# A change to a kernel

A Trainium2 kernel in raw Bass. Each change is traced through the code before it is run; then its result is given, and at the end why.

## The inputs

From the reference program:

~~~python
kernel_name = 'mk_adaln_ffn_d1_seqx_r4_70ee34'
~~~

The reference program's inputs, by name, type and shape:

~~~text
x: float32 [64, 64, 512]
itok_B_0_7: int32 [64]
fside_8xS_0: float32 [8, 64]
L0_cond_weights: float32 [8, 64, 64]
L0_ffn_gate_weight: float32 [16, 512]
L0_ffn_expert_bias: float32 [16]
L0_ffn_gate_proj: float32 [16, 256, 512]
L0_ffn_up_proj: float32 [16, 256, 512]
L0_ffn_down_proj: float32 [16, 512, 256]
L0_ffn_shared_gate: float32 [256, 512]
L0_ffn_shared_up: float32 [256, 512]
L0_ffn_shared_down: float32 [512, 256]
~~~

## The kernel

This version passes the check below. Parts that the changes do not touch are left out, as marked.

~~~python
from contextlib import ExitStack
import concourse.bass as bass
from concourse import mybir
F32 = mybir.dt.float32
F32R = mybir.dt.float32r
F16 = mybir.dt.float16
I32 = mybir.dt.int32
U32 = mybir.dt.uint32
ALU = mybir.AluOpType
ACT = mybir.ActivationFunctionType
AX = mybir.AxisListType
P = 128
B, C, H = 64, 64, 512
N = B * C
NT = N // P
E, TOPK = 16, 4
NG, GS, TOPG = 4, 4, 2
SCALING = 2.5
I = 256
HK, IK = H // P, I // P
UP = HK * 2 * I
EW = UP + IK * H
BC = 16
NB = NT // BC
LEAD = 8
BE = BC * E
SPLITS = 3
NS = 8
NR = (N * TOPK + E * (P - 1)) // P
NRP = NR + NR % 2
RING = 8
# ... lines 32 to 35 left out
QUADS = 4
Q = P // QUADS
# ... lines 38 to 42 left out
PAD_SETS = 4
PADS = PAD_SETS * P
PIECES = 3
PW = EW // PIECES
LAST_PIECE = (2 * SPLITS - 1) * PIECES - 1
ENTRIES = 2
PAIRS = ENTRIES * TOPK
DUO = 2
ENTRY_RING = 4
X_CHUNK = 4
BIG = 3.0e38
ROUTE_STEPS = {0: ("groups",), 1: ("best_groups",), 2: ("top_experts",), 3: ("ties",), 4: ("counts",), 5: ("weights",),
               6: ("ranks",), 7: ("take_turns", "starts"), 8: ("slots", "keys"), 9: ("top_slots",), 10: ("places",),
               11: ("words",), 12: ("columns",), 13: ("tables",), 15: ("read_words",), 22: ("fill_idx",),
               24: ("read_sp_words",)}
# ... lines 58 to 71 stand in the diff
HIGHS = {18: (1, 0), 19: (1, 1), 20: (1, 2), 24: (2, 0), 28: (2, 1), 31: (2, 2)}
LOWS = {21: ((1, 0),), 23: ((1, 1),), 24: ((1, 2),), 26: ((2, 0),), 29: ((2, 1),), 31: ((2, 2),)}
RAW_LOADS = {15: 1, 16: 2, 23: 3, 31: 4}
# ... lines 75 to 84 stand in the diff
FIRST_GATHER = 20
GATHERS = {20: (0, 1), 21: (2, 3), 22: (4, 5), 23: (6, 7), 25: (8, 9), 26: (10, 11), 27: (12, 13)}
class Tile:
    def __init__(self, rnd, slot):
        self.rnd, self.slot = rnd, slot
    def __add__(self, d):
# ... lines 91 to 93 left out
def tile_at(n):
    return Tile(n // RING, n % RING)
def run_tiles(eng, first, head, rounds, tail, step, slot=None):
    for n in range(first, first + head):
        step(tile_at(n), n, n - first)
# ... lines 99 to 105 left out
    for n in range(start, start + tail):
        step(tile_at(n), n, n - start)
def build(nc, x, x_pairs, itok, fside, cond_w, gate_w, expert_bias, ffn_w, out):
    x_rows = x.rearrange("b c t -> (b c) t")
    h_rows = nc.dram_tensor("h_rows", [N + PADS, H + E], F32).ap()
    with ExitStack() as ctx:
# ... lines 112 to 118 left out
        before = sb("before", [P, P])
        ones = sb("ones", [P, P])
        key16 = sb("key16", [P, E])
        group_c = sb("group_c", [P, BC, NG])
        iota_tile = sb("iota_tile", [P, NRP])
        lane_q = sb("lane_q", [P, P, DUO], F16)
        tile_q = sb("tile_q", [P, NRP, DUO], F16)
        token_no = sb("token_no", [P, NT])
        warm = sb("warm", [P, 1])
        pad_rows = sb("pad_rows", [P, NRP])
# ... lines 129 to 135 left out
        gate_sb = sb("gate_sb", [P, HK * Q])
        logitsT = sb("logitsT", [P, P])
        ebias = sb("ebias", [P, E])
# ... lines 139 to 158 left out
        def home(flat, size):
            at = [0]
            def take(shape):
# ... lines 162 to 164 left out
                part = flat[0:shape[0], at[0]:at[0] + n]
                at[0] += n
                assert at[0] <= size
# ... lines 168 to 178 left out
        mask = in_raw([P, NB, LEAD + BC, E])
        masked = sb("masked", [P, BE])
        pair_sums = in_raw([P, BC * NG, 6])
        group_sum = sb("group_sum", [P, BC * NG])
        beats = sb("beats", [P, BC, NG * NG])
        group_up = sb("group_up", [P, BC, NG])
        group_down = sb("group_down", [P, BC, NG])
        top8 = sb("top8", [P, NT, 8])
        above = sb("above", [P, BE])
        ties = [sb(f"ties{k}", [P, BC, LEAD + E]) for k in range(3)]
        top_ties = sb("top_ties", [P, BC, TOPK])
        n_ties = sb("n_ties", [P, BC])
        cum_part = [in_raw([P, LEAD + BC, E]) for k in range(2)]
# ... lines 192 to 194 left out
        w_sum = sb("w_sum", [P, BC])
# ... lines 196 to 218 left out
        first = in_x([E, NRP])
# ... lines 220 to 222 left out
        prep_ends = in_x([E, NRP])
# ... lines 224 to 227 left out
        sp_rows = sb("sp_rows", [1, NRP])
        sp_pairs = sb("sp_pairs", [1, NRP // 2])
        sp_word = sb("sp_word", [1, NRP // SP_PACK], I32)
# ... lines 231 to 235 left out
        entry = sb("entry", [P, ENTRY_RING, PAIRS // DUO, NRP, DUO], F16)
# ... lines 237 to 242 left out
        psY = [ps(f"psY{i}") for i in range(2)]
        psH = ps("psH")
        psM = ps("psM")
        psLT, psL = psH[:, 2 * P:3 * P], psH[:, 3 * P:4 * P]
        consts = sem("consts")
        pool_step = sem("pool_step")
        small_loaded = sem("small_loaded")
# ... lines 250 to 256 left out
        high_ready = sem("high_ready")
        low_done = sem("low_done")
        x_in = [sem(f"x_in{s}") for s in range(X_PAIRS)]
        cond_w_ready = sem("cond_w_ready")
# ... lines 261 to 271 left out
        a_xT_ready = sem("a_xT_ready")
        logits_done = sem("logits_done")
        logitsT_ready = sem("logitsT_ready")
        logits_turned = sem("logits_turned")
        scored = sem("scored")
# ... lines 277 to 306 left out
        SMALL = 2 * 16
# ... lines 308 to 311 left out
        def split_slot(raw_piece, split_piece):
            at = split_piece * PW
            return (raw_w[:, bass.ds(raw_piece * PW, PW)], split_w[:, bass.ds(at, PW)],
                    split_w[:, bass.ds(at + EW, PW)])
        def first_piece(turn, j):
            return split_slot(turn % 2 * PIECES + j, turn * 2 * PIECES + j)
# ... lines 318 to 321 left out
        def load_pair(eng, m):
            at = m % X_PAIRS * 2
            eng.dma_start(x_ring[:, at:at + 2, :].rearrange("p s h -> p (s h)"), x_pairs[m]).then_inc(x_in[m % X_PAIRS], 16)
        def shared_tile(n):
            return (n - KEPT_IN_X) % NT
        def kept_xT(tile):
            if tile >= NT - KEPT_IN_X:
                return x_ring[:, tile % RING, :]
            at = (1 + tile // KEPT) * 2 * EW + KEPT_ORDER[tile % KEPT] * H
            return kept_w[:, at:at + H]
        def is_shared(n):
            return n is not None and n < NT
        def h_bank(n):
            return (psY if n // 2 % 2 == 0 else psGU)[n % 2]
        block = ctx.enter_context(nc.Block())
        @block.sync
        def _(sp):
# ... lines 339 to 350 stand in the diff
                    t = tile_at(n)
                    sp.wait_ge(h_ready, n + 1)
                    sp.dma_start(rows(t, h_rows), tok_ring[:, t.slot, 0:H]).then_inc(h_stored[t.slot], 16)
            def load_raw(turn, odd):
                expert = sp.value_load(order[0:1, bass.ds(turn, 1)], min_val=0, max_val=E - 1)
                sp.dma_start(raw_w[:, bass.ds(odd * EW, EW)],
                             ffn_w[bass.ds(expert, 1), :, :].rearrange("o p w -> (o p) w")
                             ).then_inc(raw_loaded, 16)
            def shuffle(t, n, w_slot, tiles):
                if n is None or n >= NT + RING:
                    sp.wait_ge(turned, t.done(tiles - NT - RING))
                    sp.sem_inc(sp_clear, 1)
                for k in range(tiles):
                    sp.wait_ge(gathered[t.slot + k], (t.rnd - (NT // RING - 1)) * 16)
                    sp.sem_inc(sp_clear, 1)
                duo = t.slot // DUO_TILES
                for quad in range(QUADS):
                    q = quad * Q
                    x_part = x_duo[q:q + Q, duo, :, 0:tiles, :]
                    sp.dma_start(x_part.rearrange("b j w e -> b (j w) e") if tiles == DUO_TILES else x_part[:, :, 0, :],
                                 tok_ring[:, t.slot:t.slot + tiles, quad * P:(quad + 1) * P]
                                 ).then_inc(shuffled[duo], 16)
                sp.dma_start(w_ring[:, w_slot:w_slot + tiles, :], tok_ring[:, t.slot:t.slot + tiles, H:H + E]
                             ).then_inc(shuffled[duo], 16)
            def shared_step(t, n):
                if n in RAW_LOADS:
                    turn = RAW_LOADS[n]
                    if turn == 1:
                        sp.wait_ge(order_ready, 1)
                    else:
                        sp.wait_ge(low_done, PIECES * (turn - 1))
                        sp.wait_ge(raw_loaded, 16 * (turn - 1))
                    load_raw(turn, turn % 2)
            kept = []
            def routed_step(t, n):
                k = t.slot % SP_PACK
                if k == 0:
                    kept[:] = [sp.value_load(sp_word[0:1, bass.ds(
                        t.rnd * (RING // SP_PACK) + (t.slot // SP_PACK - NT // SP_PACK), 1)])]
                word = (kept[0] >> (SP_BITS * k)) & ((1 << SP_BITS) - 1)
                with sp.If(word):
                    turn = (word >> 1).with_bounds(min_val=0, max_val=E)
                    with sp.If(turn):
                        sp.wait_ge(low_done, (turn + 1) * PIECES)
                        sp.sem_inc(sp_clear, 1)
                        sp.wait_ge(raw_loaded, (turn + 1) * 16)
                        sp.sem_inc(sp_clear, 1)
                        load_raw(turn + 2, turn & 1)
                    with sp.If(word & 1):
                        for d in range(1, YRING):
                            before_t = t + -d
                            sp.wait_ge(scattered[before_t.slot % YRING], (y_round(before_t) + 2) * 16)
                            sp.sem_inc(sp_clear, 1)
                    sp.sem_inc(sp_clear, 1)
                sp.wait_ge(y_ready, t.done(1))
                sp.sem_inc(scatter_ok, 1)
            def step(t, n, j):
                if t.slot % DUO_TILES == 0:
                    if n is None:
                        shuffle(t + SHUFFLE_AHEAD, None, (j + SHUFFLE_AHEAD) % WRING, DUO_TILES)
                    else:
                        spread_from = EARLY_AHEAD if n <= NT else SHUFFLE_AHEAD
                        spread_to = EARLY_AHEAD if n < NT else SHUFFLE_AHEAD
                        for m in range(n + spread_from, n + spread_to + 1, DUO_TILES):
                            if NT <= m <= LAST:
                                shuffle(tile_at(m), m, m % WRING, 1 if m == LAST else DUO_TILES)
                if is_shared(n):
                    shared_step(t, n)
                else:
                    if n == NT:
                        sp.wait_ge(sp_words_ready, 1)
                    routed_step(t, n)
            run_tiles(sp, *EARLY, step, SP_HEAD)
        @block.gpsimd
        def _(pool):
            count = [0]
            def link(ins):
                count[0] += 1
                ins.then_inc(pool_step, 1)
                pool.wait_ge(pool_step, count[0])
            pool.wait_ge(blank, 2)
            link(pool.affine_select(out=ident[:], in_=ident[:], compare_op=ALU.not_equal, fill=1.0,
                                    base=0, pattern=[[-1, P]], channel_multiplier=1))
            def iota(out_ap, pattern, base, per_partition):
                link(pool.iota(out_ap, pattern, base=base, channel_multiplier=per_partition,
# ... lines 436 to 452 stand in the diff
                pool.sem_inc(consts, 1)
            def clear_pads():
                for k in range(2):
                    pads = slice(N + k * (PADS // 2), N + (k + 1) * (PADS // 2))
                    pool.dma_start(h_rows[pads, :].rearrange("(s p) e -> p s e", p=P),
                                   zeros.unsqueeze(1).to_broadcast([P, PAD_SETS // 2, H + E])
                                   ).then_inc(scattered[2 * k], 16)
                    pool.dma_start(out[pads, :].rearrange("(s p) e -> p s e", p=P),
                                   zeros[:, 0:H].unsqueeze(1).to_broadcast([P, PAD_SETS // 2, H])
                                   ).then_inc(scattered[2 * k + 1], 16)
            pool.wait_ge(itok_loaded, 16)
            for m in range(N_PAIRS):
                for n, first, second in ((2 * m, 4 * m, 4 * m + 1), (2 * m + 1, 4 * m + 3, 4 * m + 2)):
                    subjects = [pool.value_load(itok_row[0:1, b:b + 1]) & (NS - 1) for b in (first, second)]
                    if n == 0:
                        pool.wait_ge(cond_loaded, 16)
                    elif m >= X_PAIRS:
                        pool.wait_ge(cond_done, 2 * (m + 1 - X_PAIRS))
                    for half, subject in enumerate(subjects):
# ... lines 472 to 480 stand in the diff
            clear_pads()
            def gather(r):
                if r >= RING:
                    pool.wait_ge(shuffled[r % RING // DUO_TILES], 16 * SPREADS * (r // RING))
                pool.indirect_dma_start(tok_ring[:, r % RING, :], None, h_rows[:, :],
# ... lines 486 to 491 left out
            for n in range(NT):
# ... lines 493 to 495 left out
                pool.dma_start(rows(tile_at(shared_tile(n)), out), y_ring[:, s, :], accum_op=ALU.add
                               ).then_inc(scattered[s], 16)
                if n == WEIGHTS_STORE:
                    pool.wait_ge(weights_ready, NB)
                    pool.dma_start(h_rows[0:N, H:H + E].rearrange("(c p) e -> p c e", p=P), weights_te[:]
# ... lines 501 to 521 left out
        def _(act):
# ... lines 523 to 528 left out
            act.activation(warm[:], ones[:, 0:1], ACT.Sigmoid)
# ... lines 530 to 534 left out
            def split_high(turn, j):
                raw, high, low = first_piece(turn, j)
                act.activation(high, raw, ACT.Copy).then_inc(high_ready, 1)
            def copy_xT(t, n):
                if n is not None and n <= 2:
                    act.wait_ge(a_xT_ready, NT if n == 2 else shared_tile(n) + 1)
                elif not is_shared(n):
# ... lines 542 to 544 left out
                xT = kept_xT(shared_tile(n)) if is_shared(n) else psT[t.slot % 2][:]
                act.activation(xT_hi[:, t.slot % 2, :], xT, ACT.Copy).then_inc(xhi_ready, 1)
            def copy_h(n):
                t = tile_at(n)
                act.wait_ge(cond_done, n + 1)
                if n >= RING:
                    act.wait_ge(h_stored[t.slot], t.rnd * 16)
                    act.wait_ge(a_xposed, n + 1 - RING)
                act.activation(tok_ring[:, t.slot, 0:H], h_bank(n)[:], ACT.Identity,
                               bias=bias_tok[:, n:n + 1]).then_inc(h_ready, 1)
            def keep_xT(n):
                if n == DVE_COPIES:
# ... lines 557 to 562 stand in the diff
            for m in range(N_PAIRS + 1):
                pair = (2 * m, 2 * m + 1)
                if m < N_PAIRS:
                    for n in pair:
                        copy_h(n)
                if 2 * m > DVE_COPIES:
# ... lines 569 to 580 stand in the diff
                    split_high(0, SHARED_HIGH[m])
                elif m == FIRST_X_COPY:
# ... lines 583 to 590 stand in the diff
                    act.wait_ge(down_done, t.done(-1))
                act.activation(hidT_hi[:, t.slot % 2, :], psH[:, 0:I], ACT.Copy).then_inc(hidhi_ready, 1)
            def copy_y(t, n):
                s = t.slot % YRING
                act.wait_ge(down_done, t.done(1))
                if n == 0:
# ... lines 597 to 599 left out
                act.activation(y_ring[:, s, :], psY[t.slot % 2][:], ACT.Copy).then_inc(y_ready, 1)
            def next_weights(t, word):
                turn = (word >> 8) & 31
                raw_piece, split_piece = word & 7, (word >> 3) & 31
                def piece(k):
                    raw, high, low = split_slot((raw_piece + k).with_bounds(min_val=0, max_val=2 * PIECES - 1),
                                                (split_piece + k).with_bounds(min_val=0, max_val=LAST_PIECE))
                    act.activation(high, raw, ACT.Copy).then_inc(high_ready, 1)
                with act.If(turn):
                    act.wait_ge(raw_loaded, turn * 16)
                    act.sem_inc(act_clear, 1)
                    piece(0)
                    more_pieces = word >> 13
                    with act.If(more_pieces):
                        act.wait_ge(down_done, t.done(-1))
                        piece(1)
                        with act.If(more_pieces >> 1):
                            piece(2)
                            act.sem_inc(act_clear, 1)
                        act.sem_inc(act_clear, 1)
                    act.sem_inc(act_clear, 1)
            def scale_lanes(g):
                act.wait_ge(places_ready, 2 * (g + 1))
                s = g % ENTRY_RING
                half = PAIRS // DUO // ENTRIES
                for k in range(ENTRIES):
                    lanes = lane1h[:, s, k * half:(k + 1) * half, :, :].rearrange("p d l q -> p (d l q)")
                    act.activation(lanes, lanes, ACT.Copy, scale=token_no[:, g * ENTRIES + k:g * ENTRIES + k + 1]
                                   ).then_inc(entry_ready, 1)
            def step(t, n, j):
# ... lines 630 to 648 left out
                elif n in HIGHS:
# ... lines 650 to 652 left out
                    act.wait_ge(xT_ready, KEPT_IN_X + (turn - 1) * KEPT + (j + 1) * (KEPT // PIECES))
# ... lines 654 to 656 left out
            act.activation(warm[:], ones[:, 0:1], ACT.Silu)
            run_tiles(act, *FFN, step, ACT_HEAD)
            copy_hidT(tile_at(LAST), LAST)
            act.wait_ge(y_ready, LAST - 1)
            for n in (LAST - 1, LAST):
                copy_y(tile_at(n), n)
        @block.tensor
        def _(pe):
            pe.wait_ge(blank, 2)
            for _ in range(WARM_UP):
                pe.matmul(psM[:, 0:P], ones[:], ones[:], start=True, stop=True)
            pe.wait_ge(consts, 1)
            def bias():
                pe.wait_ge(subj_ready, 1)
                subj = subj1h[:, :].rearrange("n (c two) -> n two c", two=2)
                for half in range(2):
                    mm = pe.matmul(psH[:, half * NT:(half + 1) * NT], fside2[:], subj[:, half, :],
                                   start=True, stop=True)
                mm.then_inc(bias_ps, 1)
            def transposes(dst, src, parts):
                for k in range(parts):
                    mm = pe.transpose(dst[:, k * P:(k + 1) * P], src[:, k * P:(k + 1) * P], ident[:])
                return mm
            def positions(b):
                if b == 0:
                    pe.wait_ge(consts, 2)
                pe.wait_ge(cum_ready, b + 1)
                if b > 0:
                    pe.wait_ge(pos_read, b)
                pe.matmul(psM[:, 0:BE], before[:], mask[:, b, LEAD:, :].rearrange("p c e -> p (c e)"), start=True, stop=False)
                mm = pe.matmul(psM[:, 0:BE], ones[:], cum[:, b * BC:(b + 1) * BC, :].rearrange("p c e -> p (c e)"),
                               start=False, stop=True)
                if b == NB - 1:
                    mm = pe.matmul(psM[:, BE:BE + E], ones[:], cum[:, NT, :], start=True, stop=True)
                mm.then_inc(pos_done, 1)
            def group_logits(g):
                pe.wait_ge(a_xT_ready, (g + 1) * LOGIT_TILES)
                if g > 0:
                    pe.wait_ge(scored, g)
                for k in range(HK):
                    for j in range(LOGIT_TILES):
                        mm = pe.matmul(psLT[j * Q:(j + 1) * Q, :], gate_sb[:, k * Q:(k + 1) * Q],
                                       kept_xT(g * LOGIT_TILES + j)[:, k * P:(k + 1) * P],
                                       start=(k == 0), stop=(k == HK - 1), tile_position=(0, j * Q))
                mm.then_inc(logits_done, 1)
            def turn_logits(g):
                pe.wait_ge(logitsT_ready, g + 1)
                if g > 0:
                    pe.wait_ge(scored, g)
                pe.transpose(psL, logitsT[:], ident[:]).then_inc(logits_turned, 1)
            def cond(m):
                at = m % X_PAIRS * 2
# ... lines 709 to 711 left out
                for k, (n, rows_at, cols_at) in enumerate(((2 * m, 0, 0), (2 * m, C, C), (2 * m + 1, 0, C), (2 * m + 1, C, 0))):
                    if m == 0:
                        pe.wait_ge(cond_w_ready, k + 1)
                    elif k == 0:
                        pe.wait_ge(cond_w_ready, 4 * (m + 1))
                    mm = pe.matmul(h_bank(n)[cols_at:cols_at + C, :], cw_ring[rows_at:rows_at + C, n % RING, 0:C],
                                   x_ring[rows_at:rows_at + C, at + n % 2, :], start=True, stop=True,
                                   tile_position=(rows_at, cols_at))
                    if k % 2 == 1:
                        mm.then_inc(cond_done, 1)
            def turn_h(n):
                pe.wait_ge(h_ready, n + 1)
# ... lines 724 to 757 stand in the diff
                    for k, (column, rows_e) in enumerate(terms):
                        mm = pe.matmul(psT[0][0:1, at:at + rows_e.shape[1]], column, rows_e[:, :],
                                       start=(k == 0), stop=(k == len(terms) - 1))
                    return mm
                def col(k):
                    return e_cols[:, k:k + 1]
# ... lines 764 to 768 left out
            def sp_table():
                pe.matmul(psT[1][0:1, 0:NRP], e_cols[:, USED:USED + 1], first[:], start=True, stop=False)
                pe.matmul(psT[1][0:1, 0:NRP], raw_col[:], prep_ends[:], start=False, stop=True
# ... lines 772 to 777 left out
            def weights(t, n):
# ... lines 779 to 781 left out
                at = pe.snap((word >> 6).with_bounds(min_val=0, max_val=SPLITS - 1) * (2 * EW))
                return lambda col: split_w[:, bass.ds(at + col, H)], word & 63
            def split_product(dst, high, low, slot, parts, w, col):
                for k in range(parts):
                    c = slice(k * P, (k + 1) * P)
                    for a, at in ((high, 0), (high, EW), (low, 0)):
                        mm = pe.matmul(dst, a[:, slot, c], w(at + col + k * H), start=(k == 0 and a is high and at == 0),
                                       stop=(k == parts - 1 and a is low))
                return mm
            def gate_up(t, n, w, needed):
                if needed is not None:
                    pe.wait_ge(low_done, needed)
# ... lines 794 to 796 left out
                split_product(psGU[t.slot % 2][:], xT_hi, xT_lo, t.slot % 2, HK, w, 0).then_inc(gu_done, 1)
            def down(t, n, w):
# ... lines 799 to 801 left out
                split_product(psY[t.slot % 2][:], hidT_hi, hidT_lo, t.slot % 2, IK, w, UP).then_inc(down_done, 1)
            def fill_slots(g):
# ... lines 804 to 807 left out
                for q in range(PAIRS):
                    d, half = q // DUO, q % DUO
                    mm = pe.matmul(psM[:, 0:NRP], lane1h[:, s, d, :, half], entry[:, s, d, :, half],
                                   start=(g == 0 and q == 0), stop=(g == N_GROUPS - 1 and q == PAIRS - 1),
                                   skip_group_check=True)
                mm.then_inc(table_done, 1)
            pe.wait_ge(h_ready, NT)
            pe.wait_ge(low_done, PIECES)
            kept = []
            def step(t, n, j):
                if j == 0:
                    kept.clear()
# ... lines 820 to 826 stand in the diff
                if n != 0:
                    xpose_hid(t + -1, None if n is None else n - 1)
                if n in PE_POS_FFN:
                    positions(PE_POS_FFN[n])
                elif n == PE_WORDS:
                    word_tables()
                elif n == PE_SP_WORDS:
# ... lines 834 to 841 left out
            xpose_hid(tile_at(LAST), LAST)
            for n in (LAST - 1, LAST):
                down(tile_at(n), n, weights(tile_at(n), n)[0])
        @block.vector
        def _(v):
# ... lines 847 to 852 left out
            def link(ins):
                put(ins)
                settle()
# ... lines 856 to 871 left out
            v.memset(ones[:], 1.0).then_inc(blank, 1)
            v.memset(zeros, 0.0).then_inc(blank, 1)
            v.wait_ge(consts, 1)
# ... lines 875 to 877 left out
            for half in range(2):
                a, b = half * C, half * C + C
                v.tensor_copy(bias_tok[a:b, :], psH[a:b, half * NT:(half + 1) * NT]).then_inc(bias_ready, 1)
            put(v.memset(beats[:], 0.0))
            for k in range(3):
                put(v.memset(ties[k][:], 0.0))
            put(v.memset(mask[:], 0.0))
            put(v.memset(cum_part[0][:], 0.0))
            put(v.memset(cum_part[1][:], 0.0))
            put(v.memset(cum[:, 0, :], 0.0))
# ... lines 888 to 896 stand in the diff
                return table[:, b * BE:(b + 1) * BE]
            def route_groups(b):
                v.wait_ge(scored, (b + 1) * BC // LOGIT_TILES)
                tt(per_chunk(masked[:], E), per_chunk(batch(scores, b), E), over_chunks(ebias[:], BC), ALU.add)
                settle()
# ... lines 902 to 908 left out
            def best_groups(b):
                four = masked[:].rearrange("p (g j) -> p g j", j=GS)
                sums = per_chunk(group_sum[:], NG)
                for d in range(1, NG):
                    last = d + (NG + 1) * (NG - 1 - d)
                    tt(beats[:, :, d:last + 1:NG + 1], sums[:, :, d:NG], sums[:, :, 0:NG - d], ALU.is_gt)
                settle()
                put(v.tensor_reduce(group_up[:], beats[:].rearrange("p c (a b) -> p c a b", b=NG), AX.X, ALU.add))
                put(v.tensor_reduce(group_down[:], beats[:].rearrange("p c (a b) -> p c b a", b=NG), AX.X, ALU.add))
                settle()
                tt(group_down[:], group_down[:], group_c[:], ALU.add)
# ... lines 920 to 924 left out
            def top_experts(b):
                for c in range(BC):
                    put(v.max(top8[:, b * BC + c, :], masked[:, c * E:(c + 1) * E]))
                settle()
                values = per_chunk(masked[:], E)
                top = top8[:, b * BC:(b + 1) * BC, 0:TOPK]
                least = top[:, :, TOPK - 1:TOPK]
                equal = ties[0][:, :, LEAD:]
                tt(equal, values, least.to_broadcast([P, BC, E]), ALU.is_equal)
                tt(top_ties[:], top, least.to_broadcast([P, BC, TOPK]), ALU.is_equal)
                tt(per_chunk(above[:], E), values, least.to_broadcast([P, BC, E]), ALU.is_gt)
# ... lines 936 to 939 left out
            def chosen_experts(b):
# ... lines 941 to 945 left out
                tt(order_ok, ties[2][:, :, LEAD:], n_ties[:].unsqueeze(2).to_broadcast([P, BC, E]), ALU.is_le)
# ... lines 947 to 951 left out
            def count_slots(b):
# ... lines 953 to 956 left out
                v.tensor_tensor(cum[:, b * BC + 1:(b + 1) * BC + 1, :], counts[2][:, LEAD:, :],
                                cum[:, b * BC:b * BC + 1, :].to_broadcast([P, BC, E]), ALU.add).then_inc(cum_ready, 1)
                v.wait_ge(cum_ready, b + 1)
            def route_weights(b):
# ... lines 961 to 971 left out
                v.tensor_scalar(weights_te[:, b * BC:(b + 1) * BC, :], num, SCALING, None, ALU.mult
# ... lines 973 to 979 left out
            (rank, used2, big, e0, span, tmp, third, turn2, before_start, key, base, level, is_last
# ... lines 981 to 986 left out
            def expert_ranks():
                read_positions(NB - 1)
                ts(tiles_i[:], total, float(P - 1), None, ALU.add)
                stt(size_key[:], total, float(E), key16[:], ALU.mult, ALU.add)
                settle()
                ts(tiles_i[:], tiles_i[:], P.bit_length() - 1, None, ALU.logical_shift_right)
                tt(pairs1[:], of_j(size_key[:]), of_e(size_key[:]), ALU.is_gt)
# ... lines 994 to 997 left out
            def expert_turns():
                ts(used2, tiles_e[:], 0.0, 2.0, ALU.is_gt, ALU.mult)
                ts(used, tiles_e[:], 0.0, None, ALU.is_gt)
# ... lines 1001 to 1006 left out
                ts(span, rank, 4.0, n2[:, 0:1], ALU.mult, ALU.subtract)
# ... lines 1008 to 1014 left out
            def expert_starts():
# ... lines 1016 to 1023 left out
                tt(not_last, used, is_last, ALU.subtract)
# ... lines 1025 to 1030 left out
            def expert_keys():
                tt(end, start, tiles_e[:], ALU.add)
                ts(before_start, start, -1.0, None, ALU.add)
                stt(key, turn, -float(PIECES), start, ALU.mult, ALU.add)
                ts(base, third, float(2 * PIECES * 8), None, ALU.mult)
                settle()
                stt(key, key, 64.0, used, ALU.add, ALU.mult)
                stt(base, odd_i, float(PIECES), base, ALU.mult, ALU.add)
# ... lines 1039 to 1041 left out
            def expert_words():
                put(v.tensor_reduce(prep, pairs2[:], AX.X, ALU.max))
                ts(tmp, turn, float(PIECES), -float(2 * PIECES + 64), ALU.mult, ALU.add)
                stt(act_k, turn, 256.0, base, ALU.mult, ALU.add)
                ts(level, turn, float(PIECES), 1.0, ALU.mult, ALU.add)
                ts(pe_k, turn, float(PIECES), float(PIECES), ALU.mult, ALU.add)
# ... lines 1048 to 1051 left out
                ts(base, base, 16.0, None, ALU.mult)
# ... lines 1053 to 1055 left out
                stt(dve_k, level, 4096.0, base, ALU.mult, ALU.add)
                settle()
                stt(prep_end, prep, float(PIECES - 1), before_start, ALU.add, ALU.min)
                settle()
                tt(tmp, prep, prep_end, ALU.subtract)
                settle()
                ts(act_more, tmp, float(PIECES - 1), 8192.0, ALU.add, ALU.mult)
                ts(dve_more, tmp, float(PIECES - 1), 262144.0, ALU.add, ALU.mult)
# ... lines 1064 to 1071 left out
            def tile_tables():
                tiles = iota_tile[0:E, 0:NR]
# ... lines 1074 to 1077 left out
                ts(first[:], iota_tile[0:E, :], col(START), None, ALU.is_equal)
                ts(from_prep[:], tiles, col(PREP), None, ALU.is_ge)
                ts(prep_ends[:], iota_tile[0:E, :], col(PREP_END), None, ALU.is_equal)
                ts(takes[:], iota_tile[0:E, 0:E + SPLITS + 2], col(TURN), None, ALU.is_equal)
                settle()
                tt(running[:], begun[:], over[:], ALU.subtract)
                stt(preparing[:], tiles, col(PREP_END), from_prep[:], ALU.is_le, ALU.mult)
                settle()
                v.scalar_tensor_tensor(out=piece_no[:], in0=tiles, scalar=col(PREP), in1=preparing[:],
                                       op0=ALU.subtract, op1=ALU.mult).then_inc(tables_ready, 1)
# ... lines 1088 to 1092 left out
            def read_sp_words():
                v.wait_ge(sp_words_summed, 1)
                put(v.tensor_copy(sp_rows[:], psT[1][0:1, 0:NRP]))
# ... lines 1096 to 1103 left out
            def token_slots():
                in_batches = slot_e[:].rearrange("p (b c e) -> p b c e", c=BC, e=E)
# ... lines 1106 to 1125 left out
            def make_entries(g):
                if g == 0:
                    v.wait_ge(consts, 3)
# ... lines 1129 to 1132 left out
                def duos(ap, n):
                    return ap.rearrange("p (d q) -> p d q", q=DUO).unsqueeze(2).to_broadcast(
                        [P, PAIRS // DUO, n, DUO])
                def every(ap):
                    return ap.unsqueeze(1).to_broadcast([P, PAIRS // DUO, ap.shape[1], DUO])
                v.tensor_tensor(entry[:, s], every(tile_q[:]), duos(slot_tile[:, pairs], NRP), ALU.is_equal
# ... lines 1139 to 1148 stand in the diff
                settle()
                stt(table_up[:], table[:], 0.0, table[:], ALU.is_gt, ALU.subtract)
                stt(table_pad[:], table[:], 0.0, pad_rows[:, 0:NR], ALU.is_equal, ALU.mult)
                settle()
                ts(table_up[:], table_up[:], -1.0, float(N // 2), ALU.mult, ALU.add)
                settle()
                v.tensor_tensor(idx_all[:], table_up[:], table_pad[:], ALU.add).then_inc(slots_ready, 1)
            def split_x(t, n):
                v.wait_ge(xhi_ready, t.done(1))
                xT = kept_xT(shared_tile(n)) if is_shared(n) else psT[t.slot % 2][:]
                v.tensor_tensor(xT_lo[:, t.slot % 2, :], xT, xT_hi[:, t.slot % 2, :].bitcast(F32),
                                ALU.subtract).then_inc(xT_ready, 1)
            def turn_x(t):
                v.wait_ge(xT_ready, t.done(-1))
                v.wait_ge(shuffled[t.slot // DUO_TILES], (t.rnd - (NT // RING - 1)) * 16 * SPREADS)
                v.transpose(psT[t.slot % 2][:].rearrange("p (k b j) -> p k j b", k=HK, j=QUADS),
                            x_duo[:, t.slot // DUO_TILES, :, t.slot % DUO_TILES, :].rearrange(
                                "p j (k a) -> p k j a", k=HK)).then_inc(turned, 1)
            def split_hid(t):
                v.wait_ge(hidhi_ready, t.done(1))
                v.tensor_tensor(hidT_lo[:, t.slot % 2, :], psH[:, 0:I], hidT_hi[:, t.slot % 2, :].bitcast(F32),
                                ALU.subtract).then_inc(hidT_ready, 1)
            def mix(t, n, w_slot, expert):
# ... lines 1172 to 1174 left out
                half = t.slot % 2
                gate, up = silu[:, half, :], psGU[half][:, I:2 * I]
                if expert is None:
                    ins = v.tensor_tensor(hid[:, half, :], gate, up, ALU.mult)
                else:
                    ins = v.scalar_tensor_tensor(out=hid[:, half, :], in0=gate,
# ... lines 1181 to 1183 left out
            def next_weights(word):
                level = (word >> 12) & 63
                raw_piece, split_piece = (word >> 4) & 7, (word >> 7) & 31
                def piece(k):
                    raw, high, low = split_slot((raw_piece + k).with_bounds(min_val=0, max_val=2 * PIECES - 1),
                                                (split_piece + k).with_bounds(min_val=0, max_val=LAST_PIECE))
                    v.wait_ge(high_ready, level + k)
                    v.sem_inc(dve_clear, 1)
                    v.tensor_tensor(low, raw, high.bitcast(F32), ALU.subtract).then_inc(low_done, 1)
                with v.If(level):
                    piece(0)
                    more_pieces = word >> 18
                    with v.If(more_pieces):
                        piece(1)
                        with v.If(more_pieces >> 1):
                            piece(2)
                            v.sem_inc(dve_clear, 1)
                        v.sem_inc(dve_clear, 1)
                    v.sem_inc(dve_clear, 1)
            def route_part(n):
                for part in ROUTE_STEPS.get(n, ()):
                    if part == "groups":
                        route_groups(NB - 1)
                    elif part == "best_groups":
                        best_groups(NB - 1)
                    elif part == "top_experts":
                        top_experts(NB - 1)
                    elif part == "ties":
                        chosen_experts(NB - 1)
                    elif part == "counts":
                        read_positions(NB - 2)
                        count_slots(NB - 1)
                    elif part == "weights":
                        route_weights(NB - 1)
                    elif part == "ranks":
                        expert_ranks()
                    elif part == "take_turns":
                        expert_turns()
                    elif part == "starts":
                        expert_starts()
                    elif part == "slots":
                        token_slots()
                    elif part == "keys":
                        expert_keys()
                    elif part == "top_slots":
                        top_slots()
                    elif part == "places":
                        slot_places()
                    elif part == "words":
                        expert_words()
                    elif part == "columns":
                        expert_columns()
                    elif part == "tables":
                        tile_tables()
                    elif part == "read_words":
                        read_words()
                    elif part == "read_sp_words":
                        read_sp_words()
                    elif part == "fill_idx":
# ... lines 1243 to 1245 left out
                for turn, j in LOWS.get(n, ()):
                    split_low(turn, j)
            def step(t, n, j):
                expert = None
                if n == NT:
                    v.wait_ge(words_ready, 1)
                    v.wait_ge(low_done, PIECES * SPLITS)
# ... lines 1253 to 1255 left out
                if n is None or n < LAST:
                    split_x(t + 1, None if n is None else n + 1)
                if n is None or NT - 2 <= n < LAST - 1:
                    turn_x(t + 2)
                if is_shared(n):
                    route_part(n)
                mix(t, n, (j if n is None else n) % WRING, expert)
                if n != 0:
# ... lines 1264 to 1278 stand in the diff
                v.wait_ge(scattered[s], (y_round(t) + 1) * 16)
                v.tensor_copy(y_ring[:, s, :], psY[t.slot % 2][:]).then_inc(y_ready, 1)
            run_tiles(v, *EARLY, step, DVE_HEAD)
            copy_y(tile_at(LAST - 2))
            split_hid(tile_at(LAST))
def kernel(x, itok_B_0_7, fside_8xS_0, L0_cond_weights, L0_ffn_gate_weight, L0_ffn_expert_bias,
           L0_ffn_gate_proj, L0_ffn_up_proj, L0_ffn_down_proj, L0_ffn_shared_gate, L0_ffn_shared_up,
           L0_ffn_shared_down):
    import numpy as np
# ... lines 1288 to 1292 left out
    def quad_columns(w):
        e, n, k = w.shape
        return w.transpose(0, 2, 1).reshape(e, QUADS, HK, Q, n).transpose(0, 1, 3, 2, 4).reshape(e, P, HK, n)
    def both(gate, up, order):
        return np.concatenate([order(np.asarray(gate)), order(np.asarray(up))], axis=3).reshape(-1, P, UP)
    gate_up = np.concatenate([both(L0_ffn_gate_proj, L0_ffn_up_proj, quad_columns),
                              both(np.asarray(L0_ffn_shared_gate)[None], np.asarray(L0_ffn_shared_up)[None], columns)])
    down = np.concatenate([L0_ffn_down_proj, np.asarray(L0_ffn_shared_down)[None]])
    ffn_w = np.concatenate([gate_up, columns(down).reshape(E + 1, P, IK * H)], axis=2)
    fours = np.asarray(x).reshape(N_PAIRS, 4, C, H)
    x_pairs = np.stack([fours[:, 0:2].reshape(N_PAIRS, P, H), fours[:, 3:1:-1].reshape(N_PAIRS, P, H)], axis=2)
    arrays = {
        "x": np.ascontiguousarray(x),
        "x_pairs": np.ascontiguousarray(x_pairs.reshape(N_PAIRS, P, 2 * H)),
        "itok": np.ascontiguousarray(itok_B_0_7),
        "fside": np.tile(np.asarray(fside_8xS_0), (1, 2)),
# ... lines 1309 to 1315 stand in the diff
    args = [nc.dram_tensor(n, a.shape, mybir.dt.from_np(a.dtype), kind="ExternalInput").ap()
            for n, a in arrays.items()]
    out = nc.dram_tensor("out", [N + PADS, H], F32, kind="ExternalOutput").ap()
    build(nc, *args, out)
    r = run(nc, [arrays], core_ids=[0])
    return r.results[0]["out"][:N].reshape(B, C, H)
~~~

## The check

Each version is built for the chip and then run in the instruction-level simulator with its race detector on. The run must end, and the outputs must be finite and agree with the reference within bounds. A version can fail by a data race, a semaphore race, a deadlock, NaN or inf, wrong values, a read of memory that it has not written, or a refusal by the build. The simulator fills memory that was never written with NaN and refuses most reads of bytes that still belong to an earlier tile. The race detector takes semaphore waits and drains, with what follows from them, as order. Queue order serves between TensorE's matmuls and transposes, except in the row-tile case below; on another engine it does not order a compute instruction's write after an earlier compute instruction's read, whatever the distance. It also counts as data races, when nothing orders them, two engines on one PSUM bank and 32-partition quadrant, reads included; two matmuls from different row tiles of one tiling mode into one bank and quadrant; and two Pool instructions in which different Q7 cores both read or both write the same 16 partitions, the cores being counted from each operand's start partition. A wait on an engine's compute instruction covers its earlier compute instructions. Most reads of SBUF or PSUM bytes last written under another tensor's name are refused, padding included.

## Change 1, to the kernel above

~~~diff
--- before.py
+++ after.py
@@ -58,14 +58,13 @@
 ENTRY_STEPS = {10: (0,), 11: (1,), 12: (2,), 14: (3, 4), 15: (5,), 16: (6, 7), 17: (8, 9), 18: (10, 11),
                19: (12, 13), 20: (14, 15)}
 N_GROUPS = NT // ENTRIES
-PE_POS = {15: 0}
 PE_POS_FFN = {5: 1}
 PE_WORDS = 14
 PE_SP_WORDS = 15
-SHARED_LOAD = 4
-SHARED_HIGH = {8: 0, 9: 1, 10: 2}
-PAIR_TABLES = 7
-DVE_COPIES = 16
+SHARED_LOAD = 3
+SHARED_HIGH = {6: 0, 7: 1, 8: 2}
+SHARED_LOW = {11: 0, 13: 1, 15: 2}
+DVE_COPIES = 18
 KEPT_IN_X = RING
 KEPT = 2 * EW // H
 KEPT_ORDER = [k * (KEPT // 2) + 2 * j + i for j in range(PIECES) for k in range(2) for i in range(2)]
@@ -75,10 +74,10 @@
 WARM_UP = 8
 SP_HEAD, ACT_HEAD, DVE_HEAD = 76, 3, 77
 N_PAIRS = NT // 2
+LATE_CONSTS = range(3, 8)
 X_PAIRS = RING // 2
 LOGIT_TILES = P // Q
-LOGIT_GROUPS = NT // LOGIT_TILES - 1
-DIRECT = LOGIT_GROUPS * LOGIT_TILES
+LOGIT_GROUPS = NT // LOGIT_TILES
 X_COPIES = {1: 1, 5: 2, 9: 3, 13: 4, 17: 5, 21: 6, 25: 7}
 FIRST_X_COPY = 15
 WEIGHTS_STORE = 3
@@ -339,12 +338,13 @@
             sp.dma_start(cond_sb[:], cond_w).then_inc(cond_loaded, 16)
             sp.dma_start(itok8[:], itok.partition_broadcast(NS)).then_inc(fside_loaded, 16)
             sp.dma_start(fside2[:], fside).then_inc(fside_loaded, 16)
-            sp.dma_start(gate_sb[:], gate_w).then_inc(small_loaded, 16)
-            sp.dma_start(ebias[:], expert_bias.partition_broadcast(P)).then_inc(small_loaded, 16)
             for m in range(N_PAIRS):
                 if m + X_PAIRS < N_PAIRS:
                     sp.wait_ge(cond_done, 2 * (m + 1))
                     load_pair(sp, m + X_PAIRS)
+                if m == 0:
+                    sp.dma_start(gate_sb[:], gate_w).then_inc(small_loaded, 16)
+                    sp.dma_start(ebias[:], expert_bias).then_inc(small_loaded, 16)
                 if m == SHARED_LOAD:
                     sp.dma_start(raw_w[:, 0:EW], ffn_w[E]).then_inc(shared_loaded, 16)
                 for n in (2 * m, 2 * m + 1):
@@ -436,17 +436,22 @@
                                allow_small_or_imprecise_dtypes=True))
             iota(part_no[:], [[0, 1]], 0, 1)
             pool.sem_inc(consts, 1)
-            def late_consts():
-                link(pool.affine_select(out=before[:], in_=ones[:], compare_op=ALU.is_gt, fill=0.0,
-                                        base=0, pattern=[[1, P]], channel_multiplier=-1))
-                iota(key16[:], [[-1, E]], E, 0)
-                iota(group_c[:], [[0, BC], [-1, NG]], TOPG, 0)
-                iota(iota_tile[:], [[1, NRP]], 0, 0)
-                iota(pad_rows[:], [[0, NRP // PAD_SETS], [P, PAD_SETS]], N - N // 2, 1)
-                half = NT // 2
-                iota(token_no[:, 0:half], [[P, half]], -N // 2, 1)
-                iota(token_no[:, half:NT], [[P, half]], 1, 1)
-                pool.sem_inc(consts, 1)
+            mid = NT // 2
+            def late_const(m):
+                if m == 3:
+                    link(pool.affine_select(out=before[:], in_=ones[:], compare_op=ALU.is_gt, fill=0.0,
+                                            base=0, pattern=[[1, P]], channel_multiplier=-1))
+                elif m == 4:
+                    iota(key16[:], [[-1, E]], E, 0)
+                    iota(group_c[:], [[0, BC], [-1, NG]], TOPG, 0)
+                elif m == 5:
+                    iota(iota_tile[:], [[1, NRP]], 0, 0)
+                elif m == 6:
+                    iota(pad_rows[:], [[0, NRP // PAD_SETS], [P, PAD_SETS]], N - N // 2, 1)
+                elif m == 7:
+                    iota(token_no[:, 0:mid], [[P, mid]], -N // 2, 1)
+                    iota(token_no[:, mid:NT], [[P, mid]], 1, 1)
+                    pool.sem_inc(consts, 1)
             def entry_consts():
                 iota(lane_q[:], [[1, P], [0, DUO]], 0, 0)
                 iota(tile_q[:], [[1, NRP], [0, DUO]], 0, 0)
@@ -472,9 +477,9 @@
                         a, b = half * C, half * C + C
                         pool.tensor_copy(cw_ring[a:b, n % RING, 0:C],
                                          cond_sb[a:b, bass.ds(subject * C, C)]).then_inc(cond_w_ready, 1)
-                if m == PAIR_TABLES:
+                if m in LATE_CONSTS:
                     pool.wait_ge(cond_w_ready, 4 * (m + 1))
-                    late_consts()
+                    late_const(m)
             pool.wait_ge(cond_w_ready, 2 * NT)
             entry_consts()
             pool.wait_ge(blank, 3)
@@ -557,6 +562,7 @@
                     act.wait_ge(a_xT_ready, DVE_COPIES)
                 act.wait_ge(a_xposed, n + 1)
                 act.activation(kept_xT(n), psT[n % 2][:], ACT.Copy).then_inc(a_xT_ready, 1)
+            turned_logits = psL.rearrange("p (j q) -> p j q", q=Q)[:, :, 0:E]
             def score(first, logits):
                 act.activation(scores[:, first * E:(first + LOGIT_TILES) * E].rearrange("p (j e) -> p j e", e=E),
                                logits, ACT.Sigmoid).then_inc(scored, 1)
@@ -569,12 +575,12 @@
                     for n in pair:
                         keep_xT(n - 2)
                 g, phase = divmod(m - 2, 2)
-                if 0 <= g < LOGIT_GROUPS and phase == 1:
+                if 0 <= g < LOGIT_GROUPS - 1 and phase == 1:
                     act.wait_ge(logits_done, g + 1)
                     act.activation(logitsT[:], psLT, ACT.Copy).then_inc(logitsT_ready, 1)
-                elif 1 <= g <= LOGIT_GROUPS and phase == 0:
+                elif 1 <= g < LOGIT_GROUPS and phase == 0:
                     act.wait_ge(logits_turned, g)
-                    score((g - 1) * LOGIT_TILES, psL.rearrange("p (j q) -> p j q", q=Q)[:, :, 0:E])
+                    score((g - 1) * LOGIT_TILES, turned_logits)
                 if m in SHARED_HIGH:
                     if SHARED_HIGH[m] == 0:
                         act.wait_ge(shared_loaded, 16)
@@ -583,8 +589,10 @@
                     copy_x(0)
                     for n in range(2):
                         copy_xT(tile_at(n), n)
-            act.wait_ge(logits_done, LOGIT_GROUPS + 1)
-            score(DIRECT, psY[0][:, 0:LOGIT_TILES * E].rearrange("p (j e) -> p j e", e=E))
+            act.wait_ge(logits_done, LOGIT_GROUPS)
+            act.activation(logitsT[:], psLT, ACT.Copy).then_inc(logitsT_ready, 1)
+            act.wait_ge(logits_turned, LOGIT_GROUPS)
+            score((LOGIT_GROUPS - 1) * LOGIT_TILES, turned_logits)
             def copy_hidT(t, n):
                 act.wait_ge(hid_xposed, t.done(1))
                 if n is None or n >= 2:
@@ -724,34 +732,24 @@
                 if n >= 2:
                     pe.wait_ge(a_xT_ready, n - 1)
                 transposes(psT[n % 2], tok_ring[:, n % RING, 0:H], HK).then_inc(a_xposed, 1)
-            def direct_logits(n):
-                pe.wait_ge(a_xT_ready, n + 1)
-                at = (n - DIRECT) * E
-                xT = kept_xT(n)
-                for k in range(HK):
-                    mm = pe.matmul(psY[0][:, at:at + E], xT[:, k * P:(k + 1) * P], gate_sb[:, k * Q:k * Q + E],
-                                   start=(k == 0), stop=(k == HK - 1))
-                return mm
             for m in range(N_PAIRS + 1):
                 if m < N_PAIRS:
                     cond(m)
                 if m == 0:
                     bias()
-                elif m == 1:
-                    pe.wait_ge(small_loaded, SMALL)
                 if m >= 1:
                     for n in (2 * m - 2, 2 * m - 1):
                         turn_h(n)
                 g, phase = divmod(m - 2, 2)
-                if 0 <= g < LOGIT_GROUPS and phase == 1:
+                if 0 <= g < LOGIT_GROUPS - 1 and phase == 1:
+                    if g == 0:
+                        pe.wait_ge(small_loaded, SMALL)
                     group_logits(g)
-                elif 1 <= g <= LOGIT_GROUPS and phase == 0:
+                elif 1 <= g < LOGIT_GROUPS and phase == 0:
                     turn_logits(g - 1)
-                if m in PE_POS:
-                    positions(PE_POS[m])
-            for n in range(DIRECT, NT):
-                mm = direct_logits(n)
-            mm.then_inc(logits_done, 1)
+            positions(0)
+            group_logits(LOGIT_GROUPS - 1)
+            turn_logits(LOGIT_GROUPS - 1)
             def word_tables():
                 pe.wait_ge(tables_ready, 1)
                 def sums(at, *terms):
@@ -820,7 +818,7 @@
                 if n == NT:
                     pe.wait_ge(words_ready, 1)
                 elif n == 1:
-                    pe.wait_ge(scored, LOGIT_GROUPS + 1)
+                    pe.wait_ge(scored, LOGIT_GROUPS)
                 at, needed = weights(t, n)
                 kept.append(at)
                 gate_up(t, n, kept[-1], needed)
@@ -888,9 +886,15 @@
             put(v.memset(place_k[:, 0:1], 9.0))
             put(v.memset(place_k[:, 1:2], 4096.0 + 16.0 * 9.0))
             settle()
+            def split_low(turn, j):
+                raw, high, low = first_piece(turn, j)
+                v.wait_ge(high_ready, PIECES * turn + j + 1)
+                v.tensor_tensor(low, raw, high.bitcast(F32), ALU.subtract).then_inc(low_done, 1)
             for n in range(DVE_COPIES):
                 v.wait_ge(a_xposed, n + 1)
                 v.tensor_copy(kept_xT(n), psT[n % 2][:]).then_inc(a_xT_ready, 1)
+                if n in SHARED_LOW:
+                    split_low(0, SHARED_LOW[n])
             v.wait_ge(consts, 2)
             v.wait_ge(small_loaded, SMALL)
             def batch(table, b):
@@ -1139,10 +1143,6 @@
                                 ).then_inc(places_ready, 1)
                 v.tensor_tensor(lane1h[:, s], every(lane_q[:]), duos(slot_lane[:, pairs], P), ALU.is_equal
                                 ).then_inc(places_ready, 1)
-            def split_low(turn, j):
-                raw, high, low = first_piece(turn, j)
-                v.wait_ge(high_ready, PIECES * turn + j + 1)
-                v.tensor_tensor(low, raw, high.bitcast(F32), ALU.subtract).then_inc(low_done, 1)
             def fill_idx():
                 v.wait_ge(table_done, N_GROUPS)
                 put(v.tensor_copy(table[:], psM[:, 0:NR]))
@@ -1264,15 +1264,13 @@
                     split_hid(t + -1)
                 if not is_shared(n):
                     next_weights(word)
-            for j in range(PIECES):
-                split_low(0, j)
             route_groups(0)
             best_groups(0)
             top_experts(0)
             chosen_experts(0)
             count_slots(0)
+            split_x(tile_at(0), 0)
             route_weights(0)
-            split_x(tile_at(0), 0)
             def copy_y(t):
                 s = t.slot % YRING
                 v.wait_ge(down_done, t.done(1))
@@ -1309,7 +1307,7 @@
         "cond_w": np.tile(np.asarray(L0_cond_weights).transpose(1, 0, 2).reshape(C, NS * C), (2, 1)),
         "gate_w": np.ascontiguousarray(np.pad(columns(np.asarray(L0_ffn_gate_weight)[None])[0],
                                               ((0, 0), (0, 0), (0, Q - E))).reshape(P, HK * Q)),
-        "expert_bias": np.ascontiguousarray(L0_ffn_expert_bias),
+        "expert_bias": np.tile(np.asarray(L0_ffn_expert_bias), (P, 1)),
         "ffn_w": np.ascontiguousarray(ffn_w),
     }
     nc = bacc.Bacc("TRN2", target_bir_lowering=False, num_devices=1)
~~~

### Trace

1. The diff, in order.
- Constants: `PE_POS` goes. `SHARED_LOAD` is 3. `SHARED_HIGH` is m = 6, 7, 8. `SHARED_LOW` gives DVE copies 11, 13, 15. `DVE_COPIES` is 18. `LOGIT_GROUPS` is 8, and `DIRECT` goes.
- SP: the `gate_sb` and `ebias` loads move into m = 0, and `expert_bias` is now read whole.
- Pool: `late_consts` is spread over m = 3..7.
- ACT: the last group is scored through `logitsT`/psL instead of psY[0].
- PE: `direct_logits` goes, the `small_loaded` wait moves, and `positions(0)`, `group_logits(7)` and `turn_logits(7)` follow the loop.
- DVE: `split_low` is interleaved with the copies, and `split_x(0)` precedes `route_weights(0)`.
- Host: `expert_bias` is tiled.

2. Loads. At m = 0 SP waits `cond_done` 2, loads pair 4, then issues `gate_sb` and `ebias`. Does cond(0) or the bias need either? `gate_sb` is read only in `group_logits`, and `ebias` only in `route_groups`. PE's first `group_logits` is at m = 3, g = 0, right after `pe.wait_ge(small_loaded, SMALL)` with SMALL = 32. Two DMAs of 16 each make 32, the full count, so partial completions cannot satisfy it. DVE keeps its own wait. The host array is (128, 16) against `ebias` [P, E], so the shapes match.

3. Shared raw load at m = 3. SP waits `cond_done` 8 and writes `raw_w[:, 0:EW]`. ACT reads it at m = 6 after `shared_loaded` 16. The bases of the `in_raw` buffers are left out. `mask` is memset before the copy loop and must survive until `positions(1)` at n = 5, and the passing program already overwrites this half in between, so `mask` cannot be in it. Setup data that might sit there would be finished: the bias copies precede DVE's a_xT increments on that engine, and the first h copies use `bias_tok`.

4. Pool constants. At m = 3: `wait_ge(cond_w_ready, 16)`, then `affine_select` through `link`, which waits on its own completion. At m = 5 the count is 24, and at m = 7 it is 32. Each m contributes 2 tiles × 2 halves = 4, so the waits equal the counts. Could a copy on partitions 64..127 overlap a full-width instruction on other Q7 cores? The wait precedes each constant, and each `link` wait precedes the next copy, so both sides are ordered. `consts` reaches 2 only at m = 7, after every late constant; DVE and PE read theirs behind `consts` 2, and ACT reads `token_no` behind `places_ready`.

5. Copies 16 and 17 move to DVE. ACT's test `2 * m > 18` first holds at m = 10, with tiles 18 and 19. At m = 16 it handles 30 and 31. All 32 are covered once. `n == DVE_COPIES` makes ACT wait for `a_xT_ready` 18, so values up to 18 come from DVE alone and later ones from ACT. No mixed increment can satisfy a wait. PE's `turn_h(18)` waits 17, so psT[0] is free of tile 16.

6. Can the new `split_low` waits close a cycle?
- j = 0: DVE has made 12 copies and waits `high_ready` 1. ACT at m = 6 needs `cond_done` for tiles 12 and 13, `a_xposed` 5 and 6, and `logits_turned` 2. PE at m = 6 turns tiles 10 and 11, needing `a_xT_ready` 10. It proceeds.
- j = 1: 14 copies are done. ACT at m = 7 needs `logits_done` 3, and PE's `group_logits(2)` needs 12. It proceeds.
- j = 2: 16 copies are done. ACT at m = 8 needs `logits_turned` 3, and PE turns tiles 14 and 15 with 14 needed. It proceeds.
- ACT at m = 10 then needs 18 copies, which need `a_xposed` 18 from PE at m = 9, fed by `h_ready` 18 from ACT at m = 8. No cycle.

7. Bytes of the early low writes. EW = 2048 + 1024 = 3072 and PW = 1024. Low pieces cover columns 3072..6143. `kept_xT` for tiles 0..23 starts at 6144 (KEPT = 12), and tiles 24..31 use `x_ring`, so these are disjoint. Could `zeros`, read late by Pool DMAs, live in that span? Its home is left out. In the starting version the low writes had no order against `clear_pads`, which runs after Pool's m = 15, so a shared home would already race there. The raw read is ordered through ACT: `shared_loaded`, then high, then `high_ready`.

8. Logits in the loop. `group_logits(g)` runs at m = 2g+3 for g = 0..6, ending at m = 15. Turns 0..6 run at m = 4..16. ACT uses the same bounds: `logitsT` copies end at m = 15 with `logits_done` 7, and score 6 is at m = 16 behind `logits_turned` 7. Both engines' conditions agree.

9. The tail. PE runs `positions(0)`, which needs `consts` 2 and `cum_ready` 1. DVE reaches `count_slots(0)` needing `scored` 4, which ACT gives at m = 10. Nothing in that chain needs group 7. `group_logits(7)` waits `a_xT_ready` 32 (ACT m = 16) and `scored` 7, so ACT's psL read is over before PE writes psLT in the same bank. ACT waits `logits_done` 8 and copies. `turn_logits(7)` waits `logitsT_ready` 8, so ACT's read is complete before PE writes psL. ACT waits `logits_turned` 8 and scores. Overwriting `logitsT` is safe because ACT already waited `logits_turned` 7. The Trainium skill's PSUM page says any two engines on one bank and quadrant collide; these waits alternate them.

10. `start=True` in psLT. Column tiles j occupy quadrants 0, 32, 64, 96, each with its own k chain. By the PSUM page a start clears bits, not data, and psL is already read. All four tiles use row position 0, so the row-tile conflict does not arise.

11. First reuse of psH after that: `xpose_hid(0)` at n = 1, behind `pe.wait_ge(scored, LOGIT_GROUPS)` = 8, the eighth score. psY[0] now carries only h tiles before FFN use, covered by `h_ready` 32. Values: `first` = 28 and `turned_logits` gives [P, 4, 16], so scores 28..31 are filled with the same product.

12. `split_x(0)` moved. It waits `xhi_ready` 1, from ACT m = 15, `copy_xT(0)` after `a_xT_ready` 25. ACT gets there without waiting on `positions(0)`. `count_slots` ends with a wait on `cum_ready`, covering the earlier DVE writes that `route_weights` reads. `route_weights(1)` runs at n = 5 amid live `xT_lo` slots, so its scratch is separate. DVE's later `scored` 8 wait comes after `cum_ready` 1, so no cycle forms.

13. Weighing. No printed line yields a fault. The riskiest new access is `group_logits(7)` and `turn_logits(7)` in psH against ACT's reads, closed by `pe.wait_ge(scored, g)` and `pe.wait_ge(logitsT_ready, g + 1)`. What remains is the unseen homes of scratch buffers. The forecast is a pass.

Verdict before the run: it passes the check (chance of passing: 86 in 100).

### Result

The version passed the check. It also gave the right result on a Trainium2 chip.

## Why change 1 passed

A near version failed with a data race:

~~~text
RaceCondition: Serialization hazard (Pool instruction with Q7 core 0 reading SBUF partitions 64-79 then Pool instruction with Q7 core 4 reading SBUF partitions 64-79): the earlier instruction is Pool instruction #23 and engine Pool is only synchronized with Pool instructions through #7 when the current instruction issues; two Q7 cores both reading, or both writing, the same 16 SBUF partitions at the same time can corrupt data and hang the Pool engine (seen on trn2 hardware). Make the Pool engine wait for the earlier instruction's completion before it issues the current one.
Earlier instruction:
[cut]
~~~

From that version to this one:

~~~diff
--- before.py
+++ after.py
@@ -75,4 +75,5 @@
 SP_HEAD, ACT_HEAD, DVE_HEAD = 76, 3, 77
 N_PAIRS = NT // 2
+LATE_CONSTS = range(3, 8)
 X_PAIRS = RING // 2
 LOGIT_TILES = P // Q
@@ -477,5 +478,7 @@
                         pool.tensor_copy(cw_ring[a:b, n % RING, 0:C],
                                          cond_sb[a:b, bass.ds(subject * C, C)]).then_inc(cond_w_ready, 1)
-                late_const(m)
+                if m in LATE_CONSTS:
+                    pool.wait_ge(cond_w_ready, 4 * (m + 1))
+                    late_const(m)
             pool.wait_ge(cond_w_ready, 2 * NT)
             entry_consts()
~~~

The easiest place to break is the Pool stream at m = 3. There `affine_select(out=before[:], in_=ones[:], ...)` reads all 128 partitions, straight after copies that read `cond_sb[a:b, ...]`, half of them starting at partition 64. The section on the check states the deciding rule: cores are counted from the operand's start partition. In a copy starting at 64, core 0 therefore reads partitions 64-79; in the full-width select, core 4 reads them.

`pool.wait_ge(cond_w_ready, 4 * (m + 1))` keeps this right. Each pair makes 2 tiles × 2 halves = 4 increments, so at m = 3 the wait asks for 16, every copy issued so far. In the other direction, `link` waits on `pool_step` after each constant, before the next copy.

The near version called `late_const(m)` with no such wait. Its message reports exactly core 0 and then core 4 reading 64-79, with Pool synchronized only through #7 while the earlier instruction is #23. The shown part names no tensors; the pair is likely an upper-half copy and the select at m = 3, since the iotas have no input. In the starting kernel `late_consts()` stood behind the same wait, at m = 7.

The version with the wait passed the check and gave the right result on the chip.

The trace in hindsight. The forecast was right. Step 4 decided it: it asked whether an upper-half copy could overlap a full-width instruction on other Q7 cores, and closed that in both directions with the counts 16, 24 and 32. Step 13 named the psH traffic as the riskiest access instead, although the near version broke at step 4's place. Steps 3, 7 and 12 leaned on left-out lines for the homes of `mask`, `zeros` and the scratch of `route_weights`. The pass settles those doubts for this check, and also step 6's question about a wait cycle.

To carry over. When Pool work on all partitions is moved between Pool copies that start at partition 64, count the cores from each operand's start and check for a completion wait on the copies before it and on the constant after it.
